# A change to a kernel

A Trainium2 kernel in raw Bass. Each change is traced through the code before it is run; then its result is given, and at the end why.

## The inputs

From the reference program:

~~~python
kernel_name = 'mk_prb_d1_jaxref_r8_3d02a6'
~~~

The reference program's inputs, by name, type and shape:

~~~text
L0_attn_x: float32 [2, 2048, 128]
L0_attn_W_in: float32 [128, 512]
L0_attn_b_in: float32 [512]
L0_attn_W_x: float32 [256, 32]
L0_attn_b_x: float32 [32]
L0_attn_W_dt: float32 [256, 256]
L0_attn_b_dt: float32 [256]
L0_attn_W_out: float32 [256, 128]
L0_attn_b_out: float32 [128]
L0_attn_A_log: float32 [256, 16]
L0_attn_D_param: float32 [256]
L0_ffn_router_w: float32 [128, 8]
L0_ffn_router_b: float32 [8]
L0_ffn_routed_w1: float32 [8, 128, 64]
L0_ffn_routed_w3: float32 [8, 128, 64]
L0_ffn_routed_w2: float32 [8, 64, 128]
L0_ffn_shared_w1: float32 [2, 128, 64]
L0_ffn_shared_w3: float32 [2, 128, 64]
L0_ffn_shared_w2: float32 [2, 64, 128]
~~~

## The kernel

This version passes the check below. Parts that the changes do not touch are left out, as marked.

~~~python
import concourse.bass as bass
from concourse import mybir
from contextlib import ExitStack
F32 = mybir.dt.float32
BF16 = mybir.dt.bfloat16
U32 = mybir.dt.uint32
ALU = mybir.AluOpType
ACT = mybir.ActivationFunctionType
EXP_LN_SET = "natural_log_exp_and_others"
P = 128
BATCH, SEQ, D = 2, 2048, 128
INNER, STATES = 256, 16
KD = INNER // P
EXPERTS, SHARED, H = 8, 2, 64
EPT = P // H
RT = EXPERTS // EPT
ET = (EXPERTS + SHARED) // EPT
CHUNK = 512
NT = CHUNK // P
CHUNKS = BATCH * SEQ // CHUNK
CPB = SEQ // CHUNK
PARTS = 3
BC = 2 * STATES
SPREAD = PARTS * (BC + EXPERTS)
EPS = 1e-5
BIG = 3.4028234e38
POOL_B = [s for s in range(STATES) if s % 2 == 1]
DVE_B = [s for s in range(STATES) if s not in POOL_B]
C_RING, Y_RING, B_RING, BX_DVE_RING, BX_POOL_RING, H_RING = 4, 4, 2, 2, 4, 8
assert len(POOL_B) % BX_POOL_RING == 0 and len(DVE_B) % BX_DVE_RING == 0
N_FIRST, N_WEIGHTS, N_SMALL = 5, 11, 4 + 2 * PARTS
ACT_STEPS, DVE_STEPS = 2 * 4, 2 * 2
SLOT = {"T0": 3, "R0": 4, "Z0": 5, "Z1": 5, "Z2": 6, "Z3": 6, "A0": 7, "A1": 7, "D0": 8, "D1": 9,
        "A2": 10, "O0": 10, "X0": 11, "A3": 12, "O1": 12, "A4": 13, "O2": 13, "O3": 14, "M0": 15,
        "M1": 16, "G0": 16, "M2": 17, "G1": 17, "M3": 18, "G2": 18, "M4": 19, "G3": 19}
JOBS = list(SLOT)
JOB_BANKS = 2
while len(JOBS) % JOB_BANKS:
    JOBS.append("--")
BANK = {job: i % JOB_BANKS for i, job in enumerate(JOBS)}
SPREAD_B, COPY_B, BX, DECAY, SCAN, SPREAD_C, COPY_C, TIMES_C, SUM = 0, -1, -1, -3, -4, -4, -5, -6, -7
STATS, RSTD, NORM, FINISH_Y = 0, 0, 2, 7
TOP2, DIFF, RATIO, TOTAL, GATES = 5, 5, 7, 8, 8
SILU_XZ, DTU, PART_1, REST_1, PART_2, REST_2, SILU_UP, RESIDUAL = 7, 12, 12, 13, 14, 15, 14, 9
class Chunk:
    def __init__(self, k, turn=None):
        self.k, self.turn, self.parity = k, turn, k % 2
    def __add__(self, d):
        return Chunk(self.k + d, self.turn)
    def count(self, per, more):
        v = per * self.k + more
        return v if self.turn is None else self.turn * (2 * per) + v
    @property
    def index(self):
        return self.count(1, 0)
    def since(self, k):
        return self.turn is not None or self.k >= k
    @property
    def first(self):
        return self.turn is None and self.k == 0
    @property
    def real(self):
        return self.turn is not None or 0 <= self.k < CHUNKS
class Steps:
    def __init__(self):
        self.n, self.turn, self.per = 0, None, 0
    def next(self):
        self.n += 1
        return self.n if self.turn is None else self.turn * self.per + self.n
    def enter(self, turn, per):
        self.turn, self.per, self.base = turn, per, self.n
    def leave(self, turns):
        assert self.n - self.base == self.per, (self.n - self.base, self.per)
        self.n, self.turn = self.base + turns * self.per, None
# ... lines 75 to 78 left out
        before = JOBS[i % len(JOBS)]
# ... lines 80 to 87 left out
def job_lives(n, job):
    return n.turn is not None or (0 <= n.k - 2 < CHUNKS if job[0] == "O" else n.real)
def at_state(c, slot, ahead):
    return c + (slot + ahead) // STATES, (slot + ahead) % STATES
def mixed_layer_program(nc, x, W_in, b_in, W_x, b_x, W_dt, b_dt, W_out, b_out, A_log, D_param,
                        router_w, router_b, routed_w1, routed_w3, routed_w2,
                        shared_w1, shared_w3, shared_w2, ident_c, rows_c, part_mask_c, iota_c, keep_c, out):
    x_v = x.rearrange("b s d -> (b s) d").rearrange("(c n p) d -> c p n d", n=NT, p=P)
    out_v = out.rearrange("b s d -> (b s) d").rearrange("(c n p) d -> c p n d", n=NT, p=P)
    ctx = ExitStack()
    with ctx:
        def sb(name, shape, dt=F32):
            return ctx.enter_context(nc.sbuf_tensor(name, shape, dt))
        def pb(name, shape):
            return ctx.enter_context(nc.psum_tensor(name, shape, F32))
        def sem(name):
            return ctx.enter_context(nc.semaphore(name))
# ... lines 105 to 118 left out
        a_log = sb("a_log", [P, KD, STATES])
        a_neg = sb("a_neg", [P, KD, STATES])
        ident = sb("ident", [P, P])
        selector = sb("selector", [SPREAD, BC + RT, P], BF16)
        rows = sb("rows", [SPREAD, BC + EXPERTS])
        part_mask = sb("part_mask", [SPREAD, 2])
        iota = sb("iota", [P, EXPERTS])
        keep = sb("keep", [P, 2, CHUNKS])
# ... lines 127 to 153 left out
        rest = sb("rest", [SPREAD, CHUNK])
        part = sb("part", [SPREAD, CHUNK], BF16)
        parts = sb("parts", [SPREAD, 2, CHUNK], BF16)
# ... lines 157 to 160 left out
        out_sb = sb("out_sb", [P, NT, D])
# ... lines 162 to 165 left out
        b_sb = sb("b_sb", [P, B_RING, CHUNK])
        c_sb = sb("c_sb", [P, C_RING, CHUNK])
        hc = sb("hc", [P, Y_RING, KD, CHUNK])
        y_ps = pb("y_ps", [P, KD, CHUNK])
        decay_ps = pb("decay_ps", [P, KD, CHUNK])
        b_ps = pb("b_ps", [P, CHUNK])
        c_ps = pb("c_ps", [P, CHUNK])
        job_ps = [pb(f"job_ps{i}", [P, CHUNK]) for i in range(JOB_BANKS)]
        s_ident = sem("identity_loaded")
        s_first = sem("first_loads")
        s_weights = sem("weights_loaded")
        s_small = sem("small_loaded")
        s_selector = sem("selector_made")
# ... lines 179 to 204 left out
        s_silu = sem("silu_done")
        s_upsilu = sem("up_silu_done")
        s_X = sem("x_dbl_done")
        s_xdbl = sem("x_dbl_read")
# ... lines 209 to 218 left out
        s_hid = sem("hid_ungated")
        s_gated = sem("hid_gated")
        s_Bps = sem("b_spread")
        s_Cps = sem("c_spread")
        s_Gps = sem("gate_spread")
        s_Bsb = sem("b_copied")
        s_Csb = sem("c_copied")
        s_bxd = sem("bx_by_dve")
        s_bxp = sem("bx_by_pool")
        s_decay = sem("decay_ready")
        s_scan = sem("scanned")
        s_carry = sem("carry_ready")
        s_hc = sem("hc_ready")
# ... lines 232 to 236 left out
        s_out = sem("out_added")
        s_sent = sem("out_sent")
        s_dve = sem("dve_step")
        s_act = sem("act_step")
        block = ctx.enter_context(nc.Block())
        def whole_run(eng, main, steps=None, per=0):
            pairs = (CHUNKS - 2) // 2
            main(Chunk(-1))
            main(Chunk(0))
            with eng.Fori(0, pairs) as turn:
                if steps:
                    steps.enter(turn, per)
                main(Chunk(1, turn))
                main(Chunk(2, turn))
                if steps:
                    steps.leave(pairs)
            main(Chunk(CHUNKS - 1))
            main(Chunk(CHUNKS))
        @block.sync
        def _(sp):
            def load_x(c):
                if c.since(2):
                    sp.wait_ge(s_xn, c.count(1, -1))
                sp.dma_start(x_t[:, c.parity], x_v[c.index]).then_inc(s_x[c.parity], 16)
            def rows_in_and_out(c):
                if c.since(1):
                    sp.wait_ge(s_out, c.count(NT, 0))
                    sp.dma_start(out_v[(c + -1).index], out_sb[:]).then_inc(s_sent, 16)
                    sp.wait_ge(s_sent, c.count(16, 0))
                sp.dma_start(x_res[:], x_v[c.index]).then_inc(s_res, 16)
            load_x(Chunk(0))
            sp.dma_start(ident[:], ident_c).then_inc(s_ident, 16)
            for dst, src in [
                (w_r[:], router_w), (w_in[:], W_in), (iota[:], iota_c),
                (w1[:, 0:EXPERTS, :], routed_w1.rearrange("e d h -> d e h")),
                (w1[:, EXPERTS:, :], shared_w1.rearrange("e d h -> d e h")),
            ]:
                sp.dma_start(dst, src).then_inc(s_first, 16)
            for dst, src in [
                (rows[:], rows_c), (part_mask[:], part_mask_c),
                (w_dt[:], W_dt.rearrange("(k p) n -> p k n", p=P)),
                (w3[:, 0:EXPERTS, :], routed_w3.rearrange("e d h -> d e h")),
                (w3[:, EXPERTS:, :], shared_w3.rearrange("e d h -> d e h")),
                (keep[:], keep_c), (d_par[:], D_param),
                (bias_out[:], b_out.rearrange("(a d) -> a d", a=1).to_broadcast([P, D])),
                (w_out[:], W_out.rearrange("(k p) n -> p k n", p=P)),
                (w2[:, 0:RT, :], routed_w2.rearrange("(j e) h d -> (e h) j d", e=EPT)),
                (w2[:, RT, :], shared_w2.rearrange("e h d -> (e h) d")),
            ]:
                sp.dma_start(dst, src).then_inc(s_weights, 16)
            load_x(Chunk(1))
            load_x(Chunk(2))
            rows_in_and_out(Chunk(0))
            with sp.Fori(0, (CHUNKS - 4) // 2) as turn:
                for k in (1, 2):
                    load_x(Chunk(k + 2, turn))
                    rows_in_and_out(Chunk(k, turn))
            load_x(Chunk(CHUNKS - 1))
            for k in range(CHUNKS - 3, CHUNKS):
                rows_in_and_out(Chunk(k))
            sp.wait_ge(s_out, NT * CHUNKS)
            sp.dma_start(out_v[CHUNKS - 1], out_sb[:]).then_inc(s_sent, 16)
            sp.wait_ge(s_sent, 16 * CHUNKS)
        @block.gpsimd
        def _(pool):
            def inverse_deviation(n):
                pool.wait_ge(s_stats, n.count(1, 1))
                pool.tensor_tensor(minus_mean[:], mean_var[:, :, 0], minus_one[:], ALU.mult)
                pool.tensor_tensor(var_eps[:], mean_var[:, :, 1], eps[:], ALU.add).then_inc(s_vareps, 1)
                pool.wait_ge(s_vareps, n.count(1, 1))
                pool.tensor_tensor(rstd[:], var_eps[:], minus_half[:], ALU.pow).then_inc(s_rstd, 1)
                pool.wait_ge(s_rstd, n.count(1, 1))
                pool.tensor_tensor(shift[:], minus_mean[:], rstd[:], ALU.mult).then_inc(s_shift, 1)
            def wide(ap):
                return ap.unsqueeze(3).to_broadcast([P, NT, 2, EXPERTS])
            def second_less_first(n):
                pool.wait_ge(s_top, n.count(1, 1))
                pool.tensor_tensor(diff[:], top[:, :, 1], top[:, :, 0], ALU.subtract).then_inc(s_diff, 1)
                pool.tensor_copy(top_f[:], top_at[:, :, 0:2]).then_inc(s_diff, 1)
            def gates(n):
                pool.wait_ge(s_gate1, n.count(1, 1))
                pool.tensor_tensor(gate[:, :, 1], ratio[:], gate[:, :, 0], ALU.mult).then_inc(s_gate2, 1)
                pool.wait_ge(s_gate2, n.count(1, 1))
                pool.tensor_tensor(pick[:], pick[:], wide(gate[:]), ALU.mult).then_inc(s_pick, 1)
                pool.wait_ge(s_pick, n.count(1, 1))
                for q in range(PARTS):
                    ins = pool.tensor_tensor(gates3[:, :, q], pick[:, :, 0], pick[:, :, 1], ALU.add)
                ins.then_inc(s_gates, 1)
            def make_selectors():
                pool.wait_ge(s_weights, 16 * N_WEIGHTS)
                pool.tensor_copy(selector[:, 0:BC], rows[:, 0:BC].unsqueeze(2).to_broadcast([SPREAD, BC, P])
                                 ).then_inc(s_selector, 1)
                pool.tensor_copy(selector[:, BC:].rearrange("r j (e h) -> r (j e) h", e=EPT),
                                 rows[:, BC:].unsqueeze(2).to_broadcast([SPREAD, EXPERTS, H])).then_inc(s_selector, 1)
            def dt_times_u(n):
                pool.wait_ge(s_dt, n.count(KD, KD))
                pool.tensor_tensor(dtu[:, n.parity], dt[:, n.parity], xz[:, n.parity, 0:KD],
                                   ALU.mult).then_inc(s_dtu, 1)
            def residual_plus_bias(c):
                pool.wait_ge(s_res, c.count(16, 16))
                pool.tensor_tensor(x_res[:], x_res[:], bias_out[:].unsqueeze(1).to_broadcast([P, NT, D]),
                                   ALU.add).then_inc(s_resid, 1)
            def bx(c, s):
                k = POOL_B.index(s)
                if k == 0:
                    pool.wait_ge(s_dtu, c.count(1, 1))
                pool.wait_ge(s_Bsb, c.count(len(POOL_B), k + 1))
                before = POOL_B[k - BX_POOL_RING]
                if k >= BX_POOL_RING:
                    pool.wait_ge(s_scan, c.count(KD * STATES, KD * (before + 1)))
                elif c.since(1):
                    pool.wait_ge(s_scan, c.count(KD * STATES, KD * (before + 1 - STATES)))
                pool.tensor_tensor(bx_pool[:, k % BX_POOL_RING], dtu[:, c.parity],
                                   b_sb[:, k % B_RING].unsqueeze(1).to_broadcast([P, KD, CHUNK]),
                                   ALU.mult).then_inc(s_bxp, 1)
            def h_times_c(c, s):
                pool.wait_ge(s_Csb, c.count(STATES, s + 1))
                pool.wait_ge(s_scan, c.count(KD * STATES, KD * (s + 1)))
                if s >= Y_RING or c.since(1):
                    pool.wait_ge(s_sum, c.count(STATES, s + 1 - Y_RING))
                pool.tensor_tensor(hc[:, s % Y_RING], h_ring[:, :, s % H_RING],
                                   c_sb[:, s % C_RING].unsqueeze(1).to_broadcast([P, KD, CHUNK]),
                                   ALU.mult).then_inc(s_hc, 1)
            def main(c):
                for slot in range(STATES):
                    n = c + 1
                    d, s = at_state(c, slot, BX)
                    if d.real and s in POOL_B:
                        bx(d, s)
                    if slot == RSTD and n.real:
                        inverse_deviation(n)
                        if n.first:
                            make_selectors()
                    if slot == DIFF and n.real:
                        second_less_first(n)
                    if slot == GATES and n.real:
                        gates(n)
                    if slot == DTU and n.real:
                        dt_times_u(n)
                    d, s = at_state(c, slot, TIMES_C)
                    if d.real:
                        h_times_c(d, s)
                    if slot == RESIDUAL and (c + -1).real:
                        residual_plus_bias(c + -1)
# ... lines 381 to 386 left out
        def _(act):
            steps = Steps()
            def normalise(n):
                act.wait_ge(s_shift, n.count(1, 1))
                for t in range(NT):
                    ins = nc.scalar.activation(xn[:, t], x_t[:, n.parity, t], ACT.Identity,
                                               scale=rstd[:, t:t + 1], bias=shift[:, t:t + 1])
                ins.then_inc(s_xn, 1)
            def transposed_rows(n):
                act.wait_ge(s_T, n.count(1, 1))
                nc.scalar.copy(xn_t[:], job_ps[BANK["T0"]][:]).then_inc(s_xnT, 1)
            def decay_rates():
                act.wait_ge(s_small, 16 * N_SMALL)
                nc.scalar.activation(a_neg[:], a_log[:], ACT.Exp).then_inc(s_a, 1)
                act.wait_ge(s_a, 1)
                nc.scalar.activation(a_neg[:], a_neg[:], ACT.Copy, scale=-1.0).then_inc(s_a, 1)
            def input_projection(n, m):
                if m == 0 and n.since(2):
                    act.wait_ge(s_yz, n.count(1, -1))
                if m == 0 and n.first:
                    decay_rates()
                act.wait_ge(s_Z, n.count(2 * KD, m + 1))
                nc.scalar.activation(xz[:, n.parity, m], job_ps[BANK[f"Z{m}"]][:], ACT.Identity,
                                     bias=bias_in[:, m:m + 1]).then_inc(s_xz, 1)
            def expert_up(n, j):
                act.wait_ge(s_A, n.count(ET, j + 1))
                nc.scalar.copy(up[:, j], job_ps[BANK[f"A{j}"]][:]).then_inc(s_up, 1)
            def first_part(n):
                if n.first:
                    act.wait_ge(s_nobias, 1)
                act.wait_ge(s_X, n.count(1, 1))
                nc.scalar.activation(rest[:], job_ps[BANK["X0"]][0:SPREAD, :], ACT.Identity,
                                     bias=bias_x3[:, 0:1]).then_inc(s_xdbl, 1)
                act.wait_ge(s_xdbl, n.count(1, 1))
                nc.scalar.copy(part[:], rest[:]).then_inc(s_p1, 1)
            def second_part(n):
                act.wait_ge(s_r1, n.count(1, 1))
                nc.scalar.copy(part[:], rest[:]).then_inc(s_p2, 1)
            def softplus_begin(n, k):
                ps = job_ps[BANK[f"D{k}"]]
                act.wait_ge(s_D, n.count(KD, k + 1))
                nc.scalar.activation(soft[:, k], ps[:], ACT.Abs, bias=bias_dt[:, k:k + 1]).then_inc(s_act, 1)
                nc.scalar.activation(dt[:, n.parity, k], ps[:], ACT.Relu, bias=bias_dt[:, k:k + 1]).then_inc(s_relu, 1)
            def softplus_end(n, k):
                act.wait_ge(s_act, steps.next())
                nc.scalar.activation(soft[:, k], soft[:, k], ACT.Exp, scale=-1.0).then_inc(s_act, 1)
                act.wait_ge(s_act, steps.next())
                nc.scalar.activation(soft[:, k], soft[:, k], ACT.Ln, bias=1.0).then_inc(s_soft, 1)
            def silu_xz(n):
                act.wait_ge(s_xz, n.count(2 * KD, 2 * KD))
                nc.scalar.activation(xz[:, n.parity], xz[:, n.parity], ACT.Silu).then_inc(s_silu, 1)
                nc.scalar.preload_act_table_set(EXP_LN_SET)
            def silu_up(n):
                act.wait_ge(s_up, n.count(ET, ET))
                nc.scalar.activation(up[:], up[:], ACT.Silu).then_inc(s_upsilu, 1)
                nc.scalar.preload_act_table_set(EXP_LN_SET)
            def gate_ratio(n):
                act.wait_ge(s_diff, n.count(2, 2))
                nc.scalar.activation(ratio[:], diff[:], ACT.Exp).then_inc(s_ratio, 1)
                act.wait_ge(s_ratio, n.count(1, 1))
                nc.scalar.activation(total[:], ratio[:], ACT.Identity, bias=1.0).then_inc(s_total, 1)
            def decay(c, s):
                if s == 0 and c.first:
                    act.wait_ge(s_a, 2)
                for k in range(KD):
                    if s == 0:
                        act.wait_ge(s_dt, c.count(KD, k + 1))
                    if s > 0 or c.since(1):
                        act.wait_ge(s_scan, c.count(KD * STATES, KD * (s - 1) + k + 1))
                    nc.scalar.activation(decay_ps[:, k], dt[:, c.parity, k], ACT.Exp,
                                         scale=a_neg[:, k, s:s + 1]).then_inc(s_decay, 1)
            def copy_c(c, s):
                act.wait_ge(s_Cps, c.count(STATES, s + 1))
                if s >= C_RING or c.since(1):
                    act.wait_ge(s_hc, c.count(STATES, s + 1 - C_RING))
                nc.scalar.copy(c_sb[:, s % C_RING], c_ps[:]).then_inc(s_Csb, 1)
            def copy_b(c, s):
                k = POOL_B.index(s)
                act.wait_ge(s_Bps, c.count(STATES, s + 1))
                if k >= B_RING or c.since(1):
                    act.wait_ge(s_bxp, c.count(len(POOL_B), k + 1 - B_RING))
                nc.scalar.copy(b_sb[:, k % B_RING], b_ps[:]).then_inc(s_Bsb, 1)
            def evacuate(n, slot):
                for job in JOBS:
                    k = int(job[1]) if job in SLOT else None
                    if SLOT.get(job) != slot - 1:
                        continue
                    if job[0] == "T":
                        transposed_rows(n)
                    if job[0] == "Z":
                        input_projection(n, k)
                    if job[0] == "A":
                        expert_up(n, k)
                    if job[0] == "X":
                        first_part(n)
                    if job[0] == "D":
                        softplus_begin(n, k)
                        softplus_end(n, k)
            def main(c):
                n = c + 1
                for slot in range(STATES):
                    d, s = at_state(c, slot, COPY_B)
                    if d.real and s in POOL_B:
                        copy_b(d, s)
                    d, s = at_state(c, slot, COPY_C)
                    if d.real:
                        copy_c(d, s)
                    d, s = at_state(c, slot, DECAY)
                    if d.real:
                        decay(d, s)
                    if n.real:
                        evacuate(n, slot)
                        if slot == NORM:
                            normalise(n)
                        if slot == RATIO:
                            gate_ratio(n)
                        if slot == PART_2:
                            second_part(n)
                        if slot == SILU_XZ:
                            silu_xz(n)
                        if slot == SILU_UP:
                            silu_up(n)
# ... lines 509 to 521 left out
        def _(dve):
            V = nc.vector
            steps = Steps()
            def every_tile(ap):
                return ap.unsqueeze(1).to_broadcast([P, NT, EXPERTS])
            def norm_stats(n):
                loaded = 16 * (n.k // 2 + 1)
                dve.wait_ge(s_x[n.parity], loaded if n.turn is None else n.turn * 16 + loaded)
                for t in range(NT):
                    ins = V.bn_stats(stats[:, t], x_t[:, n.parity, t])
                ins.then_inc(s_dve, 1)
                dve.wait_ge(s_dve, steps.next())
                V.memset(seat[:], 0.0)
                for t in range(NT):
                    ins = V.bn_aggr(mean_var[:, t], stats[:, t])
                ins.then_inc(s_stats, 1)
            def route_top(n):
# ... lines 539 to 542 left out
                V.tensor_tensor(logits[:], job_ps[BANK["R0"]][:, 0:NT * EXPERTS].rearrange("p (t e) -> p t e", t=NT),
                                every_tile(bias_r[:]), ALU.add).then_inc(s_logits, 1)
# ... lines 545 to 548 left out
                ins.then_inc(s_dve, 1)
                dve.wait_ge(s_dve, steps.next())
                V.memset(seat[:], 0.0)
                for t in range(NT):
                    ins = V.max_index(top_at[:, t], top[:, t], logits[:, t])
                ins.then_inc(s_top, 1)
            def first_gate(n):
                dve.wait_ge(s_total, n.count(1, 1))
                V.tensor_tensor(pick[:], iota[:].unsqueeze(1).unsqueeze(1).to_broadcast([P, NT, 2, EXPERTS]),
                                top_f[:].unsqueeze(3).to_broadcast([P, NT, 2, EXPERTS]), ALU.is_equal)
                V.reciprocal(gate[:, :, 0], total[:]).then_inc(s_gate1, 1)
            def take_part_1(n):
                if n.first:
                    dve.wait_ge(s_weights, 16 * N_WEIGHTS)
                dve.wait_ge(s_p1, n.count(1, 1))
                V.scalar_tensor_tensor(rest[:], part[:], part_mask[:, 0:1], rest[:], ALU.mult, ALU.add).then_inc(s_r1, 1)
            def take_part_2(n):
                dve.wait_ge(s_p2, n.count(1, 1))
                V.scalar_tensor_tensor(parts[:, n.parity], part[:], part_mask[:, 1:2], rest[:],
                                       ALU.mult, ALU.add).then_inc(s_parts, 1)
            def softplus_sum(n, k):
                dve.wait_ge(s_soft, n.count(KD, k + 1))
                V.tensor_tensor(dt[:, n.parity, k], dt[:, n.parity, k], soft[:, k], ALU.add).then_inc(s_dt, 1)
            def hidden(n, j):
                if j == 0:
                    dve.wait_ge(s_upsilu, n.count(1, 1))
                dve.wait_ge(s_M, n.count(ET, j + 1))
                V.tensor_tensor(hid[:, n.parity, j], job_ps[BANK[f"M{j}"]][:], up[:, j], ALU.mult).then_inc(s_hid, 1)
            def gated(n, j):
                dve.wait_ge(s_Gps, n.count(RT, j + 1))
                dve.wait_ge(s_hid, n.count(ET, j + 1))
                V.tensor_tensor(hid[:, n.parity, j], job_ps[BANK[f"G{j}"]][:], hid[:, n.parity, j],
                                ALU.mult).then_inc(s_gated, 1)
            def bx(c, s):
                k = DVE_B.index(s)
                if k == 0:
                    dve.wait_ge(s_dtu, c.count(1, 1))
                dve.wait_ge(s_Bps, c.count(STATES, s + 1))
                before = DVE_B[k - BX_DVE_RING]
                if k >= BX_DVE_RING:
                    dve.wait_ge(s_scan, c.count(KD * STATES, KD * (before + 1)))
                elif c.since(1):
                    dve.wait_ge(s_scan, c.count(KD * STATES, KD * (before + 1 - STATES)))
                V.tensor_tensor(bx_dve[:, k % BX_DVE_RING], b_ps[:].unsqueeze(1).to_broadcast([P, KD, CHUNK]),
                                dtu[:, c.parity], ALU.mult).then_inc(s_bxd, 1)
            def scan(c, s):
                if s in POOL_B:
                    k, src, ring = POOL_B.index(s), bx_pool, BX_POOL_RING
                    dve.wait_ge(s_bxp, c.count(len(POOL_B), k + 1))
                else:
                    k, src, ring = DVE_B.index(s), bx_dve, BX_DVE_RING
                    dve.wait_ge(s_bxd, c.count(len(DVE_B), k + 1))
                if s % H_RING == 0:
                    extra = 0 if c.turn is None and c.k == CHUNKS - 1 else s // H_RING
                    dve.wait_ge(s_carry, c.count(STATES // H_RING, 1 + extra))
                if s >= H_RING or c.since(1):
                    dve.wait_ge(s_hc, c.count(STATES, s + 1 - H_RING))
# ... lines 606 to 609 left out
            def keep_carry(c, s):
                dve.wait_ge(s_scan, c.count(KD * STATES, KD * (s + 1)))
                following = (c + 1).index
                V.tensor_scalar(carry[:, :, s + 1 - H_RING:s + 1], h_ring[:, :, :, CHUNK - 1],
                                keep[:, 0, bass.ds(following, 1)], keep[:, 1, bass.ds(following, 1)],
                                ALU.max, ALU.min).then_inc(s_carry, 1)
            def finish_y(c):
                dve.wait_ge(s_sum, c.count(STATES, STATES))
                for k in range(KD):
                    V.scalar_tensor_tensor(y_ps[:, k], xz[:, c.parity, k], d_par[:, k:k + 1], y_ps[:, k],
                                           ALU.mult, ALU.add).then_inc(s_skip, 1)
                dve.wait_ge(s_skip, c.count(KD, KD))
                V.tensor_tensor(yz[:], y_ps[:], xz[:, c.parity, KD:], ALU.mult).then_inc(s_yz, 1)
            def add_residual(c, t):
                dve.wait_ge(s_O, c.count(NT, t + 1))
                if t == 0:
                    dve.wait_ge(s_resid, c.count(1, 1))
                V.tensor_tensor(out_sb[:, t], job_ps[BANK[f"O{t}"]][:, 0:D], x_res[:, t], ALU.add).then_inc(s_out, 1)
# ... lines 628 to 646 left out
            def main(c):
                n = c + 1
                for slot in range(STATES):
                    d, s = at_state(c, slot, SCAN)
                    if d.real:
                        scan(d, s)
                        if (s + 1) % H_RING == 0 and (d + 1).real:
                            keep_carry(d, s)
                    d, s = at_state(c, slot, BX)
                    if d.real and s in DVE_B:
                        bx(d, s)
                    if c.real:
                        front(c, slot + STATES)
                    if n.real:
                        front(n, slot)
                    if slot == FINISH_Y and (c + -1).real:
                        finish_y(c + -1)
                    for t in range(NT):
                        if slot == SLOT[f"O{t}"] + 1 and (c + -1).real:
                            add_residual(c + -1, t)
# ... lines 667 to 670 left out
        def _(pe):
# ... lines 672 to 696 left out
            def project_out(c, t, ps):
                if t == 0:
                    pe.wait_ge(s_gated, c.count(RT, RT))
                    pe.wait_ge(s_hid, c.count(ET, ET))
                    pe.wait_ge(s_yz, c.count(1, 1))
                tile = slice(t * P, (t + 1) * P)
                for j in range(ET):
                    mm(ps[:, 0:D], hid[:, c.parity, j, tile], w2[:, j], start=(j == 0), stop=False)
                for k in range(KD):
                    ins = mm(ps[:, 0:D], yz[:, k, tile], w_out[:, k], start=False, stop=(k == KD - 1))
                ins.then_inc(s_O, 1)
            def front_job(n, job):
# ... lines 709 to 726 left out
                if kind == "R":
                    pe.wait_ge(s_xnT, n.count(1, 1))
                    for t in range(NT):
                        ins = mm(ps[:, t * EXPERTS:(t + 1) * EXPERTS], xn_t[:, t * P:(t + 1) * P], w_r[:],
                                 start=True, stop=True)
                    ins.then_inc(s_R, 1)
                if kind == "Z":
                    mm(ps[:], w_in[:, j * P:(j + 1) * P], xn_t[:], start=True, stop=True).then_inc(s_Z, 1)
                if kind == "A":
                    mm(ps[:], w1[:, EPT * j:EPT * (j + 1)], xn_t[:], start=True, stop=True).then_inc(s_A, 1)
                if kind == "O":
                    project_out(n + -2, j, ps)
                if kind == "X":
                    pe.wait_ge(s_silu, n.count(1, 1))
                    pe.wait_ge(s_gates, n.count(1, 1))
                    for k in range(KD):
                        mm(ps[0:PARTS * BC, :], w_x3[:, k], u[:, k], start=(k == 0), stop=(k == KD - 1))
                    for t in range(NT):
                        ins = mm(ps[PARTS * BC:SPREAD, t * P:(t + 1) * P],
                                 gates3[:, t].rearrange("p q e -> p (q e)"), ident[:], start=True, stop=True)
                    ins.then_inc(s_X, 1)
                if kind == "D":
                    for k in range(KD):
                        ins = mm(ps[:], w_dt[:, k, j * P:(j + 1) * P], u[:, k], start=(k == 0), stop=(k == KD - 1))
                    ins.then_inc(s_D, 1)
                if kind == "M":
                    mm(ps[:], w3[:, EPT * j:EPT * (j + 1)], xn_t[:], start=True, stop=True).then_inc(s_M, 1)
                if kind == "G":
                    pe.wait_ge(s_parts, n.count(1, 1))
                    mm(ps[:], selector[:, BC + j], parts[:, n.parity], start=True, stop=True).then_inc(s_Gps, 1)
            def spread_b(c, s):
                if s == 0:
                    pe.wait_ge(s_parts, c.count(1, 1))
                if s > 0 or c.since(1):
                    before, chunks = (s - 1) % STATES, 0 if s else -1
                    if before in POOL_B:
                        pe.wait_ge(s_Bsb, (c + chunks).count(len(POOL_B), POOL_B.index(before) + 1))
                    else:
                        pe.wait_ge(s_bxd, (c + chunks).count(len(DVE_B), DVE_B.index(before) + 1))
                mm(b_ps[:], selector[:, s], parts[:, c.parity], start=True, stop=True).then_inc(s_Bps, 1)
            def spread_c(c, s):
                if s > 0 or c.since(1):
                    pe.wait_ge(s_Csb, c.count(STATES, s))
                mm(c_ps[:], selector[:, STATES + s], parts[:, c.parity], start=True, stop=True).then_inc(s_Cps, 1)
            def sum_states(c, s):
                pe.wait_ge(s_hc, c.count(STATES, s + 1))
                if s == 0 and c.since(1):
                    pe.wait_ge(s_yz, c.count(1, 0))
                for d in range(KD):
                    ins = mm(y_ps[:, d], ident[:], hc[:, s % Y_RING, d], start=(s == 0), stop=(s == STATES - 1))
                ins.then_inc(s_sum, 1)
            def jobs(n, slot):
                for job in JOBS:
                    if SLOT.get(job) == slot and job_lives(n, job):
                        front_job(n, job)
            def main(c):
                for slot in range(STATES):
                    d, s = at_state(c, slot, SUM)
                    if d.real and s > 0:
                        sum_states(d, s)
                    e, i = at_state(c, slot, SPREAD_C)
                    if e.real:
                        spread_c(e, i)
                    e, i = at_state(c, slot, SPREAD_B)
                    if e.real:
                        spread_b(e, i)
                    jobs(c, slot + STATES)
                    jobs(c + 1, slot)
                    if d.real and s == 0:
                        sum_states(d, s)
            whole_run(pe, main)
_INS = ["L0_attn_x", "L0_attn_W_in", "L0_attn_b_in", "L0_attn_W_x", "L0_attn_b_x", "L0_attn_W_dt", "L0_attn_b_dt",
        "L0_attn_W_out", "L0_attn_b_out", "L0_attn_A_log", "L0_attn_D_param", "L0_ffn_router_w", "L0_ffn_router_b",
        "L0_ffn_routed_w1", "L0_ffn_routed_w3", "L0_ffn_routed_w2", "L0_ffn_shared_w1", "L0_ffn_shared_w3",
        "L0_ffn_shared_w2"]
def _constants(np):
    rows = np.zeros((SPREAD, BC + EXPERTS), np.float32)
    mask = np.zeros((SPREAD, 2), np.float32)
    for q in range(PARTS):
        for i in range(BC):
            rows[q * BC + i, i] = 1
        for e in range(EXPERTS):
            rows[PARTS * BC + q * EXPERTS + e, BC + e] = 1
        for r in (slice(q * BC, (q + 1) * BC), slice(PARTS * BC + q * EXPERTS, PARTS * BC + (q + 1) * EXPERTS)):
            mask[r, 0] = -1.0 if q >= 1 else 0.0
            mask[r, 1] = -1.0 if q >= 2 else 0.0
    keep = np.zeros((P, 2, CHUNKS), np.float32)
    for c in range(CHUNKS):
        if c % CPB:
            keep[:, 0, c], keep[:, 1, c] = -BIG, BIG
    iota = np.tile(np.arange(EXPERTS, dtype=np.float32), (P, 1))
    return [("ident", np.eye(P, dtype=np.float32)), ("rows", rows), ("part_mask", mask), ("iota", iota),
            ("keep", keep)]
def kernel(**inputs):
# ... lines 821 to 824 left out
    arrays, args = {}, []
# ... lines 826 to 828 left out
    for name, a in list(data.items()) + _constants(_np):
        a = _np.ascontiguousarray(a)
        arrays[f"in_{name}_dram"] = a
        args.append(nc.dram_tensor(f"in_{name}_dram", a.shape, mybir.dt.from_np(a.dtype), kind="ExternalInput").ap())
    args.append(nc.dram_tensor("out_dram", (BATCH, SEQ, D), F32, kind="ExternalOutput").ap())
    mixed_layer_program(nc, *args)
    r = _run(nc, [arrays], core_ids=[0])
    return r.results[0]["out_dram"]
~~~

## The check

Each version is built for the chip and then run in the instruction-level simulator with its race detector on. The run must end, and the outputs must be finite and agree with the reference within bounds. A version can fail by a data race, a semaphore race, a deadlock, NaN or inf, wrong values, a read of memory that it has not written, or a refusal by the build. The simulator fills memory that was never written with NaN and refuses most reads of bytes that still belong to an earlier tile.

## Change 1, to the kernel above

~~~diff
--- before.py
+++ after.py
@@ -26,22 +26,23 @@
 BIG = 3.4028234e38
 POOL_B = [s for s in range(STATES) if s % 2 == 1]
 DVE_B = [s for s in range(STATES) if s not in POOL_B]
-C_RING, Y_RING, B_RING, BX_DVE_RING, BX_POOL_RING, H_RING = 4, 4, 2, 2, 4, 8
+ND = len(DVE_B)
+C_RING, Y_RING, B_RING, BX_DVE_RING, BX_POOL_RING, H_RING = 4, 4, 4, 2, 4, 8
 assert len(POOL_B) % BX_POOL_RING == 0 and len(DVE_B) % BX_DVE_RING == 0
 N_FIRST, N_WEIGHTS, N_SMALL = 5, 11, 4 + 2 * PARTS
 ACT_STEPS, DVE_STEPS = 2 * 4, 2 * 2
-SLOT = {"T0": 3, "R0": 4, "Z0": 5, "Z1": 5, "Z2": 6, "Z3": 6, "A0": 7, "A1": 7, "D0": 8, "D1": 9,
-        "A2": 10, "O0": 10, "X0": 11, "A3": 12, "O1": 12, "A4": 13, "O2": 13, "O3": 14, "M0": 15,
+SLOT = {"T0": 4, "R0": 5, "Z0": 6, "Z1": 6, "Z2": 7, "Z3": 7, "A0": 8, "O0": 8, "D0": 9, "A1": 9,
+        "D1": 10, "X0": 11, "A2": 12, "O1": 12, "A3": 13, "O2": 13, "A4": 14, "O3": 14, "M0": 15,
         "M1": 16, "G0": 16, "M2": 17, "G1": 17, "M3": 18, "G2": 18, "M4": 19, "G3": 19}
 JOBS = list(SLOT)
-JOB_BANKS = 2
+JOB_BANKS = 3
 while len(JOBS) % JOB_BANKS:
     JOBS.append("--")
 BANK = {job: i % JOB_BANKS for i, job in enumerate(JOBS)}
-SPREAD_B, COPY_B, BX, DECAY, SCAN, SPREAD_C, COPY_C, TIMES_C, SUM = 0, -1, -1, -3, -4, -4, -5, -6, -7
-STATS, RSTD, NORM, FINISH_Y = 0, 0, 2, 7
-TOP2, DIFF, RATIO, TOTAL, GATES = 5, 5, 7, 8, 8
-SILU_XZ, DTU, PART_1, REST_1, PART_2, REST_2, SILU_UP, RESIDUAL = 7, 12, 12, 13, 14, 15, 14, 9
+LOAD_B, SPREAD_B, BX, DECAY, SCAN, LOAD_C, TIMES_C, SUM = 2, 1, 0, -2, -3, -3, -5, -7
+STATS, RSTD, NORM, FINISH_Y, TOP2, DIFF, RATIO, TOTAL, GATES = 0, 0, 2, 6, 6, 6, 8, 9, 9
+SILU_XZ, DTU, SAVE_BC, REST_1, PART_2, REST_2, SILU_UP, RESIDUAL = 8, 12, 13, 13, 14, 14, 15, 7
+LOAD_X, LOAD_RESIDUAL, SEND = 3, 0, 15
 class Chunk:
     def __init__(self, k, turn=None):
         self.k, self.turn, self.parity = k, turn, k % 2
@@ -91,7 +92,7 @@
     return c + (slot + ahead) // STATES, (slot + ahead) % STATES
 def mixed_layer_program(nc, x, W_in, b_in, W_x, b_x, W_dt, b_dt, W_out, b_out, A_log, D_param,
                         router_w, router_b, routed_w1, routed_w3, routed_w2,
-                        shared_w1, shared_w3, shared_w2, ident_c, rows_c, part_mask_c, iota_c, keep_c, out):
+                        shared_w1, shared_w3, shared_w2, ident_c, rows_c, part_mask_c, iota_c, keep_c, bc_rows, out):
     x_v = x.rearrange("b s d -> (b s) d").rearrange("(c n p) d -> c p n d", n=NT, p=P)
     out_v = out.rearrange("b s d -> (b s) d").rearrange("(c n p) d -> c p n d", n=NT, p=P)
     ctx = ExitStack()
@@ -119,8 +120,8 @@
         a_log = sb("a_log", [P, KD, STATES])
         a_neg = sb("a_neg", [P, KD, STATES])
         ident = sb("ident", [P, P])
-        selector = sb("selector", [SPREAD, BC + RT, P], BF16)
-        rows = sb("rows", [SPREAD, BC + EXPERTS])
+        selector = sb("selector", [SPREAD, ND + RT, P], BF16)
+        rows = sb("rows", [SPREAD, ND + EXPERTS])
         part_mask = sb("part_mask", [SPREAD, 2])
         iota = sb("iota", [P, EXPERTS])
         keep = sb("keep", [P, 2, CHUNKS])
@@ -169,7 +170,6 @@
         y_ps = pb("y_ps", [P, KD, CHUNK])
         decay_ps = pb("decay_ps", [P, KD, CHUNK])
         b_ps = pb("b_ps", [P, CHUNK])
-        c_ps = pb("c_ps", [P, CHUNK])
         job_ps = [pb(f"job_ps{i}", [P, CHUNK]) for i in range(JOB_BANKS)]
         s_ident = sem("identity_loaded")
         s_first = sem("first_loads")
@@ -219,10 +219,10 @@
         s_hid = sem("hid_ungated")
         s_gated = sem("hid_gated")
         s_Bps = sem("b_spread")
-        s_Cps = sem("c_spread")
         s_Gps = sem("gate_spread")
-        s_Bsb = sem("b_copied")
-        s_Csb = sem("c_copied")
+        s_saved = sem("bc_saved")
+        s_Bsb = [sem(f"b_loaded_{i}") for i in range(B_RING)]
+        s_Csb = [sem(f"c_loaded_{i}") for i in range(C_RING)]
         s_bxd = sem("bx_by_dve")
         s_bxp = sem("bx_by_pool")
         s_decay = sem("decay_ready")
@@ -239,31 +239,67 @@
         s_dve = sem("dve_step")
         s_act = sem("act_step")
         block = ctx.enter_context(nc.Block())
-        def whole_run(eng, main, steps=None, per=0):
-            pairs = (CHUNKS - 2) // 2
-            main(Chunk(-1))
-            main(Chunk(0))
+        def whole_run(eng, main, steps=None, per=0, first=1, last=CHUNKS - 2):
+            chunks = [Chunk(k) for k in range(-1, CHUNKS + 1)]
+            pairs = (last - first + 1) // 2
+            for c in chunks[:first + 1]:
+                main(c)
             with eng.Fori(0, pairs) as turn:
                 if steps:
                     steps.enter(turn, per)
-                main(Chunk(1, turn))
-                main(Chunk(2, turn))
+                main(Chunk(first, turn))
+                main(Chunk(first + 1, turn))
                 if steps:
                     steps.leave(pairs)
-            main(Chunk(CHUNKS - 1))
-            main(Chunk(CHUNKS))
+            for c in chunks[last + 2:]:
+                main(c)
         @block.sync
         def _(sp):
             def load_x(c):
                 if c.since(2):
                     sp.wait_ge(s_xn, c.count(1, -1))
                 sp.dma_start(x_t[:, c.parity], x_v[c.index]).then_inc(s_x[c.parity], 16)
-            def rows_in_and_out(c):
+            def load_residual(c):
                 if c.since(1):
-                    sp.wait_ge(s_out, c.count(NT, 0))
-                    sp.dma_start(out_v[(c + -1).index], out_sb[:]).then_inc(s_sent, 16)
                     sp.wait_ge(s_sent, c.count(16, 0))
                 sp.dma_start(x_res[:], x_v[c.index]).then_inc(s_res, 16)
+            def send(c):
+                sp.wait_ge(s_out, c.count(NT, NT))
+                sp.dma_start(out_v[c.index], out_sb[:]).then_inc(s_sent, 16)
+            def save_bc(n):
+                sp.wait_ge(s_xdbl, n.count(1, 1))
+                sp.dma_start(bc_rows[n.parity], rest[0:BC, :]).then_inc(s_saved, 16)
+            def load_b(c, s):
+                k = POOL_B.index(s)
+                if k == 0 and c.turn is None:
+                    sp.wait_ge(s_saved, c.count(16, 16))
+                if k >= B_RING or c.since(1):
+                    sp.wait_ge(s_bxp, c.count(len(POOL_B), k + 1 - B_RING))
+                sp.dma_start(b_sb[:, k % B_RING], bc_rows[c.parity, s:s + 1, :].to_broadcast([P, CHUNK])
+                             ).then_inc(s_Bsb[k % B_RING], 16)
+            def load_c(c, s):
+                if s >= C_RING or c.since(1):
+                    sp.wait_ge(s_hc, c.count(STATES, s + 1 - C_RING))
+                sp.dma_start(c_sb[:, s % C_RING],
+                             bc_rows[c.parity, STATES + s:STATES + s + 1, :].to_broadcast([P, CHUNK])
+                             ).then_inc(s_Csb[s % C_RING], 16)
+            def main(c):
+                n = c + 1
+                for slot in range(STATES):
+                    d, s = at_state(c, slot, LOAD_B)
+                    if d.real and s in POOL_B:
+                        load_b(d, s)
+                    d, s = at_state(c, slot, LOAD_C)
+                    if d.real:
+                        load_c(d, s)
+                    if slot == SAVE_BC and n.real:
+                        save_bc(n)
+                    if slot == LOAD_X and (n + 1).real and (n + 1).since(2):
+                        load_x(n + 1)
+                    if slot == LOAD_RESIDUAL and (c + -1).real:
+                        load_residual(c + -1)
+                    if slot == SEND and (c + -1).real:
+                        send(c + -1)
             load_x(Chunk(0))
             sp.dma_start(ident[:], ident_c).then_inc(s_ident, 16)
             for dst, src in [
@@ -285,18 +321,9 @@
             ]:
                 sp.dma_start(dst, src).then_inc(s_weights, 16)
             load_x(Chunk(1))
-            load_x(Chunk(2))
-            rows_in_and_out(Chunk(0))
-            with sp.Fori(0, (CHUNKS - 4) // 2) as turn:
-                for k in (1, 2):
-                    load_x(Chunk(k + 2, turn))
-                    rows_in_and_out(Chunk(k, turn))
-            load_x(Chunk(CHUNKS - 1))
-            for k in range(CHUNKS - 3, CHUNKS):
-                rows_in_and_out(Chunk(k))
-            sp.wait_ge(s_out, NT * CHUNKS)
-            sp.dma_start(out_v[CHUNKS - 1], out_sb[:]).then_inc(s_sent, 16)
+            whole_run(sp, main, first=2, last=CHUNKS - 3)
             sp.wait_ge(s_sent, 16 * CHUNKS)
+            sp.wait_ge(s_saved, 16 * CHUNKS)
         @block.gpsimd
         def _(pool):
             def inverse_deviation(n):
@@ -324,10 +351,10 @@
                 ins.then_inc(s_gates, 1)
             def make_selectors():
                 pool.wait_ge(s_weights, 16 * N_WEIGHTS)
-                pool.tensor_copy(selector[:, 0:BC], rows[:, 0:BC].unsqueeze(2).to_broadcast([SPREAD, BC, P])
+                pool.tensor_copy(selector[:, 0:ND], rows[:, 0:ND].unsqueeze(2).to_broadcast([SPREAD, ND, P])
                                  ).then_inc(s_selector, 1)
-                pool.tensor_copy(selector[:, BC:].rearrange("r j (e h) -> r (j e) h", e=EPT),
-                                 rows[:, BC:].unsqueeze(2).to_broadcast([SPREAD, EXPERTS, H])).then_inc(s_selector, 1)
+                pool.tensor_copy(selector[:, ND:].rearrange("r j (e h) -> r (j e) h", e=EPT),
+                                 rows[:, ND:].unsqueeze(2).to_broadcast([SPREAD, EXPERTS, H])).then_inc(s_selector, 1)
             def dt_times_u(n):
                 pool.wait_ge(s_dt, n.count(KD, KD))
                 pool.tensor_tensor(dtu[:, n.parity], dt[:, n.parity], xz[:, n.parity, 0:KD],
@@ -340,7 +367,8 @@
                 k = POOL_B.index(s)
                 if k == 0:
                     pool.wait_ge(s_dtu, c.count(1, 1))
-                pool.wait_ge(s_Bsb, c.count(len(POOL_B), k + 1))
+                loads = len(POOL_B) // B_RING
+                pool.wait_ge(s_Bsb[k % B_RING], c.count(16 * loads, 16 * (k // B_RING + 1)))
                 before = POOL_B[k - BX_POOL_RING]
                 if k >= BX_POOL_RING:
                     pool.wait_ge(s_scan, c.count(KD * STATES, KD * (before + 1)))
@@ -350,7 +378,8 @@
                                    b_sb[:, k % B_RING].unsqueeze(1).to_broadcast([P, KD, CHUNK]),
                                    ALU.mult).then_inc(s_bxp, 1)
             def h_times_c(c, s):
-                pool.wait_ge(s_Csb, c.count(STATES, s + 1))
+                loads = STATES // C_RING
+                pool.wait_ge(s_Csb[s % C_RING], c.count(16 * loads, 16 * (s // C_RING + 1)))
                 pool.wait_ge(s_scan, c.count(KD * STATES, KD * (s + 1)))
                 if s >= Y_RING or c.since(1):
                     pool.wait_ge(s_sum, c.count(STATES, s + 1 - Y_RING))
@@ -455,17 +484,6 @@
                         act.wait_ge(s_scan, c.count(KD * STATES, KD * (s - 1) + k + 1))
                     nc.scalar.activation(decay_ps[:, k], dt[:, c.parity, k], ACT.Exp,
                                          scale=a_neg[:, k, s:s + 1]).then_inc(s_decay, 1)
-            def copy_c(c, s):
-                act.wait_ge(s_Cps, c.count(STATES, s + 1))
-                if s >= C_RING or c.since(1):
-                    act.wait_ge(s_hc, c.count(STATES, s + 1 - C_RING))
-                nc.scalar.copy(c_sb[:, s % C_RING], c_ps[:]).then_inc(s_Csb, 1)
-            def copy_b(c, s):
-                k = POOL_B.index(s)
-                act.wait_ge(s_Bps, c.count(STATES, s + 1))
-                if k >= B_RING or c.since(1):
-                    act.wait_ge(s_bxp, c.count(len(POOL_B), k + 1 - B_RING))
-                nc.scalar.copy(b_sb[:, k % B_RING], b_ps[:]).then_inc(s_Bsb, 1)
             def evacuate(n, slot):
                 for job in JOBS:
                     k = int(job[1]) if job in SLOT else None
@@ -485,12 +503,6 @@
             def main(c):
                 n = c + 1
                 for slot in range(STATES):
-                    d, s = at_state(c, slot, COPY_B)
-                    if d.real and s in POOL_B:
-                        copy_b(d, s)
-                    d, s = at_state(c, slot, COPY_C)
-                    if d.real:
-                        copy_c(d, s)
                     d, s = at_state(c, slot, DECAY)
                     if d.real:
                         decay(d, s)
@@ -560,6 +572,7 @@
             def take_part_1(n):
                 if n.first:
                     dve.wait_ge(s_weights, 16 * N_WEIGHTS)
+                dve.wait_ge(s_saved, n.count(16, 16))
                 dve.wait_ge(s_p1, n.count(1, 1))
                 V.scalar_tensor_tensor(rest[:], part[:], part_mask[:, 0:1], rest[:], ALU.mult, ALU.add).then_inc(s_r1, 1)
             def take_part_2(n):
@@ -583,7 +596,7 @@
                 k = DVE_B.index(s)
                 if k == 0:
                     dve.wait_ge(s_dtu, c.count(1, 1))
-                dve.wait_ge(s_Bps, c.count(STATES, s + 1))
+                dve.wait_ge(s_Bps, c.count(len(DVE_B), k + 1))
                 before = DVE_B[k - BX_DVE_RING]
                 if k >= BX_DVE_RING:
                     dve.wait_ge(s_scan, c.count(KD * STATES, KD * (before + 1)))
@@ -737,7 +750,6 @@
                 if kind == "O":
                     project_out(n + -2, j, ps)
                 if kind == "X":
-                    pe.wait_ge(s_silu, n.count(1, 1))
                     pe.wait_ge(s_gates, n.count(1, 1))
                     for k in range(KD):
                         mm(ps[0:PARTS * BC, :], w_x3[:, k], u[:, k], start=(k == 0), stop=(k == KD - 1))
@@ -746,6 +758,8 @@
                                  gates3[:, t].rearrange("p q e -> p (q e)"), ident[:], start=True, stop=True)
                     ins.then_inc(s_X, 1)
                 if kind == "D":
+                    if j == 0:
+                        pe.wait_ge(s_silu, n.count(1, 1))
                     for k in range(KD):
                         ins = mm(ps[:], w_dt[:, k, j * P:(j + 1) * P], u[:, k], start=(k == 0), stop=(k == KD - 1))
                     ins.then_inc(s_D, 1)
@@ -753,21 +767,14 @@
                     mm(ps[:], w3[:, EPT * j:EPT * (j + 1)], xn_t[:], start=True, stop=True).then_inc(s_M, 1)
                 if kind == "G":
                     pe.wait_ge(s_parts, n.count(1, 1))
-                    mm(ps[:], selector[:, BC + j], parts[:, n.parity], start=True, stop=True).then_inc(s_Gps, 1)
+                    mm(ps[:], selector[:, ND + j], parts[:, n.parity], start=True, stop=True).then_inc(s_Gps, 1)
             def spread_b(c, s):
-                if s == 0:
+                k = DVE_B.index(s)
+                if k == 0:
                     pe.wait_ge(s_parts, c.count(1, 1))
-                if s > 0 or c.since(1):
-                    before, chunks = (s - 1) % STATES, 0 if s else -1
-                    if before in POOL_B:
-                        pe.wait_ge(s_Bsb, (c + chunks).count(len(POOL_B), POOL_B.index(before) + 1))
-                    else:
-                        pe.wait_ge(s_bxd, (c + chunks).count(len(DVE_B), DVE_B.index(before) + 1))
-                mm(b_ps[:], selector[:, s], parts[:, c.parity], start=True, stop=True).then_inc(s_Bps, 1)
-            def spread_c(c, s):
-                if s > 0 or c.since(1):
-                    pe.wait_ge(s_Csb, c.count(STATES, s))
-                mm(c_ps[:], selector[:, STATES + s], parts[:, c.parity], start=True, stop=True).then_inc(s_Cps, 1)
+                if k > 0 or c.since(1):
+                    pe.wait_ge(s_bxd, c.count(len(DVE_B), k))
+                mm(b_ps[:], selector[:, k], parts[:, c.parity], start=True, stop=True).then_inc(s_Bps, 1)
             def sum_states(c, s):
                 pe.wait_ge(s_hc, c.count(STATES, s + 1))
                 if s == 0 and c.since(1):
@@ -784,29 +791,26 @@
                     d, s = at_state(c, slot, SUM)
                     if d.real and s > 0:
                         sum_states(d, s)
-                    e, i = at_state(c, slot, SPREAD_C)
-                    if e.real:
-                        spread_c(e, i)
                     e, i = at_state(c, slot, SPREAD_B)
-                    if e.real:
+                    if e.real and i in DVE_B:
                         spread_b(e, i)
                     jobs(c, slot + STATES)
                     jobs(c + 1, slot)
                     if d.real and s == 0:
                         sum_states(d, s)
-            whole_run(pe, main)
+            whole_run(pe, main, first=2, last=CHUNKS - 3)
 _INS = ["L0_attn_x", "L0_attn_W_in", "L0_attn_b_in", "L0_attn_W_x", "L0_attn_b_x", "L0_attn_W_dt", "L0_attn_b_dt",
         "L0_attn_W_out", "L0_attn_b_out", "L0_attn_A_log", "L0_attn_D_param", "L0_ffn_router_w", "L0_ffn_router_b",
         "L0_ffn_routed_w1", "L0_ffn_routed_w3", "L0_ffn_routed_w2", "L0_ffn_shared_w1", "L0_ffn_shared_w3",
         "L0_ffn_shared_w2"]
 def _constants(np):
-    rows = np.zeros((SPREAD, BC + EXPERTS), np.float32)
+    rows = np.zeros((SPREAD, ND + EXPERTS), np.float32)
     mask = np.zeros((SPREAD, 2), np.float32)
     for q in range(PARTS):
-        for i in range(BC):
-            rows[q * BC + i, i] = 1
+        for k, s in enumerate(DVE_B):
+            rows[q * BC + s, k] = 1
         for e in range(EXPERTS):
-            rows[PARTS * BC + q * EXPERTS + e, BC + e] = 1
+            rows[PARTS * BC + q * EXPERTS + e, ND + e] = 1
         for r in (slice(q * BC, (q + 1) * BC), slice(PARTS * BC + q * EXPERTS, PARTS * BC + (q + 1) * EXPERTS)):
             mask[r, 0] = -1.0 if q >= 1 else 0.0
             mask[r, 1] = -1.0 if q >= 2 else 0.0
@@ -830,6 +834,7 @@
         a = _np.ascontiguousarray(a)
         arrays[f"in_{name}_dram"] = a
         args.append(nc.dram_tensor(f"in_{name}_dram", a.shape, mybir.dt.from_np(a.dtype), kind="ExternalInput").ap())
+    args.append(nc.dram_tensor("bc_rows", (2, BC, CHUNK), F32, kind="Internal").ap())
     args.append(nc.dram_tensor("out_dram", (BATCH, SEQ, D), F32, kind="ExternalOutput").ap())
     mixed_layer_program(nc, *args)
     r = _run(nc, [arrays], core_ids=[0])
~~~

### Trace

1. The diff in order.
- Rings: `B_RING` goes from 2 to 4, and `ND` is 8.
- `SLOT` is rescheduled and `JOB_BANKS` becomes 3.
- The slot offsets are renamed: `LOAD_B` 2, `SPREAD_B` 1, `BX` 0, `LOAD_C` -3, `TIMES_C` -5, `SAVE_BC` 13, `SEND` 15.
- New DRAM tensor `bc_rows` (2, 32, 512).
- `selector` and `rows` shrink from `BC` to `ND` columns.
- `c_ps`, `s_Cps` and the ACT copies go. `s_Bsb` and `s_Csb` become lists of four, and `s_saved` is new.
- `whole_run` gets `first` and `last`.
- The sync engine gets `save_bc`, `load_b`, `load_c`, `send` and a slot-driven `main`.
- Pool waits move to the per-slot semaphores, and `take_part_1` waits `s_saved`.
- `s_Bps` now counts per DVE state.
- The wait on `s_silu` moves from job X to D0.
- `spread_c` goes and `spread_b` counts by `DVE_B`.
- `_constants` remaps the rows, and `kernel` adds `bc_rows`.

2. Does PSUM fit? `y_ps` takes 2 banks, `decay_ps` 2, `b_ps` 1 and the job tensors 3, which makes 8 banks, exactly the PSUM limit.

3. Does `whole_run` visit each chunk once? `CHUNKS` = 2*2048/512 = 8, and the list holds k = -1..8. With first=2, last=5, `chunks[:3]` gives -1, 0, 1. The loop has (5-2+1)//2 = 2 pairs, so 2, 3, 4, 5. `chunks[7:]` gives 6, 7, 8. With the defaults 1 and 6: -1, 0; three pairs 1..6; then 7, 8. Both cover all. `count` adds turn*2*per, which suits either start.

4. Is the selector right? `rows[q * BC + s, k] = 1` for even s selects B row s in each part. The gate columns start at `ND` in `rows`, in `selector` and in the G job. `spread_b` uses `selector[:, k]`. Names and indices agree.

5. Is `b_ps` protected? PE waits `s_bxd >= 8c + k` before writing it, so the previous DVE reader is done. DVE waits `s_Bps >= 8c + k + 1`. At chunk 1, k=0 the wait is 8, all of chunk 0. This holds now that only DVE reads the bank.

6. Does D0 before X still cover `u`? D0 is at slot 9 and waits `s_silu`; X0 is at slot 11 on the same in-order PE stream. Its other operand `gates3` is covered by `s_gates`. ACT handles Z2 and Z3 at slot 8 before `silu_xz` at slot 8, so no circle appears there. The bank waits lie in left-out `bank_for` and `front_job` lines.

7. Output and residual. In `main(1)`, `load_residual(0)` runs at slot 0 and `send(0)` at slot 15, waiting `s_out >= 4`; O3 is at slot 14 and added at slot 15. In `main(2)`, `load_residual(1)` waits `s_sent >= 16`. `add_residual(1, 0)` waits `s_resid`, which follows `s_res`, which follows that wait, so `out_sb` is not overwritten early. `load_x(2)` waits `s_xn >= 1`, closing the parity 0 slot.

8. B ring arithmetic. Each semaphore gets 2 loads per chunk: `loads` = 2. For k=5 the pool waits `s_Bsb[1] >= 32c + 32`, and the loader waited `s_bxp >= 8c + 2`, so load k=1 had landed and been read. One DMA in flight per semaphore. For C, `loads` = 4; state 4 waits `s_Csb[0] >= 64c + 32`, and its load waited `s_hc >= 16c + 1`. Both close.

9. Is `rest` stable while it is saved? `save_bc` reads `rest[0:32]` after `s_xdbl >= n+1`. DVE overwrites `rest` in `take_part_1` only after `dve.wait_ge(s_saved, n.count(16, 16))`. ACT only reads `rest` meanwhile. Closed.

10. Does `save_bc(n)` overwrite rows still being loaded for chunk n-2 = c-1? Its last load, `load_c(c-1, 15)`, is issued at slot 2 of `main(c)`. The save comes at slot 13. At slot 12 `load_c(c, 9)` waited `s_hc >= 16c + 6`, and pool reaches that count only after waiting for the C load of (c-1, 15). B loads of c-1 were waited for in pool order before too. Closed.

11. Who orders the save before the loads that read it? `load_b` at slot 14 addresses state 0 of c+1, not in `POOL_B`; at slot 15 it addresses state 1, k=0. The write is `sp.dma_start(bc_rows[n.parity], rest[0:BC, :]).then_inc(s_saved, 16)` at slot 13. The read is the broadcast of `bc_rows[c.parity, s:s + 1, :]`. The only direct wait is under `if k == 0 and c.turn is None:`.
- `main(-1)`: d = Chunk(0), turn None, waits `s_saved >= 16`. Ordered.
- `main(0)` and `main(1)`: d = 1 and 2, waits 32 and 48. Ordered.
- Loop, turn 0, `main(Chunk(2, turn))`: `Chunk.__add__` keeps `turn`, so d = Chunk(3, turn) and the condition is false. No wait on `s_saved >= 64`.

12. Could another wait order it in the loop? For that load `c.since(1)` is true and SP waits `s_bxp >= 8*3 + 1 - 4 = 21`, which is k=4 (state 9) of chunk 2. Pool makes that at its slot 9 for chunk 2 and needs nothing from chunk 3's save. At slot 14, `load_c(2, 11)` waits `s_hc >= 32 + 8 = 40`, state 7 of chunk 2; that needs its scan at DVE slot 10 and pool slot 12. The engine that waits for `s_saved` of chunk 3 is DVE in `take_part_1`, which follows `s_p1` of X0's slot-12 evacuation; its call site is in `front`, left out. Neither SP wait depends on it: the inputs of state 9's `bx` are chunk 2's `dtu` and B rows, and those of state 7's product are chunk 2's scan and C row. Between slots 13 and 15 SP has no other wait.

13. Does sharing the SP queue order them? The Trainium skill, on DMA bandwidth and descriptors, says it does not: a DMA that reads bytes an earlier DMA writes may see stale data even on the same engine and queue, and only the completion semaphore orders them. Here the save of 32 rows and a broadcast to 128 partitions are spread over engines independently as well. So the DRAM read of row 1 in `bc_rows[1]` is unordered with its write; the same recurs for chunks 4, 5 and 6. Chunk 7's load, issued in `main(6)` outside the loop, waits again.

14. Is anything met before that? Chunks 0 to 2 carry their save waits, and the final `s_saved` wait of 128 matches 8 saves. No circular wait appears in printed lines: at slot 15 SP loads B, whose `s_bxp` condition is old, before it waits for `s_out`. Stale rows could give wrong values too, but the unordered pair itself comes first.

15. Forecast: the one fault found is the missing completion wait between `save_bc` and `load_b` inside the loop, present on every schedule as an unordered DRAM write and read. The race detector should report it at the first loop trip, for chunk 3. Remaining doubt rests on hidden lines and on how the detector treats DMAs of one queue.

Verdict before the run: it fails with a data race (chance of passing: 8 in 100).

### Result

The version failed with a data race.

~~~text
RaceCondition: Single-core race (core 0)
READ(bc_rows) without proper synchronization with prior op WRITE(bc_rows) that updates bc_saved to 64, but this READ only waited on bc_saved >= 48. Both are SDMA packets (numbered per (queue, engine) ring, over the whole run, in the order their producers registered them): prior is packets on HWDGE queue of SP (qSPDynamicHW) engines 0,1,2,3,4,5,6,7,8,9,10,11,12,13,14,15 (#95 on engine 0); current is packets on HWDGE queue of SP (qSPDynamicHW) engines 0,1,2,3,4,5,6,7,8,9,10,11,12,13,14,15 (#97 on engine 0): the two DMAs spray these bytes over their engines differently (or the simulator does not  [cut]
Prior Instruction I-287 :  SP DMACopy wait:S[x_dbl_read]>=R[SP_tmp_219] out=[dt.float32@bc_rows_set+16384:[[512, 32], [1, 512]]] in=[dt.float32@rest_set:[[512, 32], [1, 512]]] queue=qSPDynamicHW mode=Copy oob_is_err=True cce_op=AluOpType.bypass single_packet=False ant_dge_precooked=True  update:S[bc_saved]+=16
Current Instruction I-295 :  SP DMACopy wait:S[bx_by_pool]>=R[SP_tmp_292] out=[dt.float32@b_sb_set:[[2048, 128], [1, 512]]] in=[dt.float32@bc_rows_set+16896:[[0, 128], [1, 512]]] queue=qSPDynamicHW mode=Copy oob_is_err=True cce_op=AluOpType.bypass single_packet=False ant_dge_precooked=True  update:S[b_loaded_0]+=16
~~~

## Trying a fix

Step 11 found this fault: I-295 is chunk 3's load into `b_loaded_0` from row 1 of `bc_rows[1]` (element 16896), and I-287 is the save raising `bc_saved` to 64. The read inherits only 48, chunk 2's wait. The repair must supply that wait on loop turns too.

~~~diff
--- before.py
+++ after.py
@@ -272,5 +272,5 @@
             def load_b(c, s):
                 k = POOL_B.index(s)
-                if k == 0 and c.turn is None:
+                if k == 0:
                     sp.wait_ge(s_saved, c.count(16, 16))
                 if k >= B_RING or c.since(1):
~~~

In the loop `c.count(16, 16)` gives `turn * 32` plus 64 or 80, the full count of that chunk's save, so every first B load waits. Later B loads and all C loads follow it on SP. The save was issued two slots earlier and completes without further SP work, so no new circle arises. The remaining risk is a fault in later chunks, or one resting on left-out lines, that the race at chunk 3 hid; it looks small. Chance of passing: 87 in 100.

The patched version passed the check.

The run confirms that the added wait closes the race and that no other fault shows in the simulator; the patched version was not run on a chip. It cures the fault: SP now holds the first B load of every chunk until that chunk's save has landed, and later loads of the chunk follow in SP order. The work issued behind it waits too: in the loop, the C load of state 12 of the current chunk, then `send`. The same wait at the end of `save_bc` would also order them, but earlier.

## Why change 1 failed

The rule, from the Trainium skill on DMA, is that a DMA reading bytes an earlier DMA writes must follow a wait on the earlier one's full semaphore count; a shared queue does not order them. A chip can therefore read stale rows. Before the change B and C rows did not pass through DRAM: ACT copied the C rows and the B rows of the `POOL_B` states from PSUM, and `s_Bsb` and `s_Csb` ordered each copy before its reader; DVE read the other B rows from `b_ps`, after `s_Bps`.

The trace in hindsight. Steps 11 to 13 decided it: the skipped wait, the two remaining SP waits, and the rule that one queue gives no order between a DMA's write and a later DMA's read of the same bytes. Their recounted values stand. Step 12 argued from the inputs of the two products alone, which is not enough: engine order counts too. At slot 12 pool runs `dt_times_u` of chunk 3 before state 7's product, and so waits for `s_dt` from DVE. Had the left-out `front` called `take_part_1` of chunk 3 at slot 12 before that sum, its wait for `s_saved` would have ordered the read. The message, in which the read has only 48 behind it, settles that no such order exists; the repair does not rest on `front`. The result settles the doubt in step 15 about the detector: it does not take the shared SP queue as order for this pair. The pass of the patched version agrees with steps 14 and 15, which found no circular wait in the printed lines and no second fault.

To carry over. When on-chip copies become a DRAM write followed by DMA reads, check in every loop trip, not only the peeled ones, that the reader follows a wait on the write's full count, directly or through another engine that waited for it. A condition that tells peeled calls from loop calls deserves a check of what the loop calls then lack.
